# Moving one quarter of the x·dt products from the Vector engine to the Scalar engine, with their own completion semaphore

A Trainium2 kernel in raw Bass, reviewed for correctness before it was run.

## The reference

~~~python
import numpy as np
import jax
import jax.numpy as jnp
def _softmax(x, axis=-1):
    return jax.nn.softmax(x, axis=axis)
def _gelu(x):
    return jax.nn.gelu(x, approximate=True)
def _silu(x):
    return jax.nn.silu(x)
def _sigmoid(x):
    return jax.nn.sigmoid(x)
def _layernorm(x, axis=-1, eps=1e-05):
    m = jnp.mean(x, axis=axis, keepdims=True)
    v = jnp.var(x, axis=axis, keepdims=True)
    return (x - m) / jnp.sqrt(v + eps)
def _scatter_add(tgt, idx, src, axis=0):
    return tgt.at[idx].add(src)
def _segment_sum(src, seg, n):
    return jax.ops.segment_sum(src, seg, n)
kernel_name = 'mk_seq_preln_d1_jaxref_r8_6539bb'
def setup_inputs(seed: int=0):
    np.random.seed(seed)
    _w = jnp.asarray
    def _L0_attn_setup():
        import jax, jax.numpy as jnp
        import numpy as np
        D_MODEL = 128
        H = 32
        P = 64
        N = 64
        G = 8
        K = 4
        D_INNER = H * P
        CONV_DIM = D_INNER + 2 * G * N
        D_PROJ = 2 * D_INNER + 2 * G * N + H
        GROUP_SIZE = D_INNER // G
        EPS = 1e-05
        def _rmsnorm(x, w):
            var = jnp.mean(jnp.square(x), axis=-1, keepdims=True)
            return x * jax.lax.rsqrt(var + EPS) * w
        def _silu(x):
            return x * jax.nn.sigmoid(x)
        def _mamba_layer(hidden_states, norm_w, in_proj_w, conv_w, conv_b, dt_bias, A_log, D, gate_norm_w, out_proj_w):
            B_, S, _ = hidden_states.shape
            residual = hidden_states
            x = _rmsnorm(hidden_states, norm_w)
            proj = jnp.einsum('bsd,de->bse', x, in_proj_w)
            z = proj[..., :D_INNER]
            xBC = proj[..., D_INNER:D_INNER + CONV_DIM]
            dt_raw = proj[..., D_INNER + CONV_DIM:]
            xc = jnp.swapaxes(xBC, 1, 2)
            xc = jnp.pad(xc, ((0, 0), (0, 0), (K - 1, 0)))
            xc = jax.lax.conv_general_dilated(xc, conv_w[:, None, :], window_strides=(1,), padding='VALID', dimension_numbers=('NCH', 'OIH', 'NCH'), feature_group_count=CONV_DIM)
            xc = xc + conv_b[None, :, None]
            xBC = _silu(jnp.swapaxes(xc, 1, 2))
            xs = xBC[..., :D_INNER].reshape(B_, S, H, P)
            Bg = xBC[..., D_INNER:D_INNER + G * N].reshape(B_, S, G, N)
            Cg = xBC[..., D_INNER + G * N:].reshape(B_, S, G, N)
            Bh = jnp.repeat(Bg, H // G, axis=2)
            Ch = jnp.repeat(Cg, H // G, axis=2)
            dt = jax.nn.softplus(dt_raw + dt_bias)
            A = -jnp.exp(A_log)
            dA = jnp.exp(dt * A)
            def step(h, inp):
                x_t, B_t, C_t, dA_t, dt_t = inp
                h = dA_t[..., None, None] * h + (dt_t[..., None] * x_t)[..., None] * B_t[:, :, None, :]
                y_t = jnp.einsum('bhpn,bhn->bhp', h, C_t)
                return (h, y_t)
            h0 = jnp.zeros((B_, H, P, N), hidden_states.dtype)
            tm = lambda a: jnp.swapaxes(a, 0, 1)
            _, y = jax.lax.scan(step, h0, (tm(xs), tm(Bh), tm(Ch), tm(dA), tm(dt)))
            y = jnp.swapaxes(y, 0, 1)
            y = y + D[None, None, :, None] * xs
            y = y.reshape(B_, S, D_INNER)
            g = y * _silu(z)
            gg = g.reshape(B_, S, G, GROUP_SIZE)
            var = jnp.mean(jnp.square(gg), axis=-1, keepdims=True)
            g = (gg * jax.lax.rsqrt(var + EPS)).reshape(B_, S, D_INNER) * gate_norm_w
            out = jnp.einsum('bsd,de->bse', g, out_proj_w)
            return residual + out
        key = jax.random.key(seed)
        ks = jax.random.split(key, 6)
        B_, S = (1, 256)
        sc = lambda k, shape, s=0.02: jax.random.normal(k, shape, jnp.float32) * s
        return {'hidden_states': jax.random.normal(ks[0], (B_, S, D_MODEL), jnp.float32), 'norm_w': jnp.ones((D_MODEL,), jnp.float32), 'in_proj_w': sc(ks[1], (D_MODEL, D_PROJ)), 'conv_w': sc(ks[2], (CONV_DIM, K), 0.1), 'conv_b': jnp.zeros((CONV_DIM,), jnp.float32), 'dt_bias': sc(ks[3], (H,), 0.5), 'A_log': jnp.log(jnp.arange(1, H + 1, dtype=jnp.float32)), 'D': jnp.ones((H,), jnp.float32), 'gate_norm_w': jnp.ones((D_INNER,), jnp.float32), 'out_proj_w': sc(ks[4], (D_INNER, D_MODEL))}
    _L0_attn_in = _L0_attn_setup()
    def _L0_ffn_setup():
        import jax, jax.numpy as jnp
        import numpy as np
        LN_EPS = 1e-05
        def layer_norm(x, g, b):
            mu = jnp.mean(x, axis=-1, keepdims=True)
            var = jnp.mean(jnp.square(x - mu), axis=-1, keepdims=True)
            return (x - mu) * jax.lax.rsqrt(var + LN_EPS) * g + b
        def ternary_quant(w):
            scale = 1.0 / jnp.clip(jnp.mean(jnp.abs(w)), 1e-05)
            wq = jnp.clip(jnp.round(w * scale), -1.0, 1.0) / scale
            return w + jax.lax.stop_gradient(wq - w)
        key = jax.random.key(seed)
        ks = jax.random.split(key, 3)
        dim, hidden = (128, 512)
        B, S = (8, 128)
        x = jax.random.normal(ks[0], (B, S, dim), dtype=jnp.float32)
        w1 = jax.random.normal(ks[1], (hidden, dim), dtype=jnp.float32) * 0.02
        w2 = jax.random.normal(ks[2], (dim, hidden), dtype=jnp.float32) * 0.02
        return {'x': x, 'ln1_g': jnp.ones((dim,), jnp.float32), 'ln1_b': jnp.zeros((dim,), jnp.float32), 'w1': w1, 'b1': jnp.zeros((hidden,), jnp.float32), 'ln2_g': jnp.ones((hidden,), jnp.float32), 'ln2_b': jnp.zeros((hidden,), jnp.float32), 'w2': w2, 'b2': jnp.zeros((dim,), jnp.float32)}
    _L0_ffn_in = _L0_ffn_setup()
    _d = {'L0_attn_hidden_states': _L0_attn_in['hidden_states'], 'L0_attn_norm_w': _L0_attn_in['norm_w'], 'L0_attn_in_proj_w': _L0_attn_in['in_proj_w'], 'L0_attn_conv_w': _L0_attn_in['conv_w'], 'L0_attn_conv_b': _L0_attn_in['conv_b'], 'L0_attn_dt_bias': _L0_attn_in['dt_bias'], 'L0_attn_A_log': _L0_attn_in['A_log'], 'L0_attn_D': _L0_attn_in['D'], 'L0_attn_gate_norm_w': _L0_attn_in['gate_norm_w'], 'L0_attn_out_proj_w': _L0_attn_in['out_proj_w'], 'L0_ffn_ln1_g': _L0_ffn_in['ln1_g'], 'L0_ffn_ln1_b': _L0_ffn_in['ln1_b'], 'L0_ffn_w1': _L0_ffn_in['w1'], 'L0_ffn_b1': _L0_ffn_in['b1'], 'L0_ffn_ln2_g': _L0_ffn_in['ln2_g'], 'L0_ffn_ln2_b': _L0_ffn_in['ln2_b'], 'L0_ffn_w2': _L0_ffn_in['w2'], 'L0_ffn_b2': _L0_ffn_in['b2']}
    _x0 = _d['L0_attn_hidden_states']
    _d['L0_attn_hidden_states'] = jax.random.normal(jax.random.fold_in(jax.random.key(seed), 1), (8, 512, 128), dtype=_x0.dtype)
    del _x0
    return _d
def reference(L0_attn_hidden_states, L0_attn_norm_w, L0_attn_in_proj_w, L0_attn_conv_w, L0_attn_conv_b, L0_attn_dt_bias, L0_attn_A_log, L0_attn_D, L0_attn_gate_norm_w, L0_attn_out_proj_w, L0_ffn_ln1_g, L0_ffn_ln1_b, L0_ffn_w1, L0_ffn_b1, L0_ffn_ln2_g, L0_ffn_ln2_b, L0_ffn_w2, L0_ffn_b2):
    def _L0_attn_ref(hidden_states, norm_w, in_proj_w, conv_w, conv_b, dt_bias, A_log, D, gate_norm_w, out_proj_w):
        import jax, jax.numpy as jnp
        import numpy as np
        D_MODEL = 128
        H = 32
        P = 64
        N = 64
        G = 8
        K = 4
        D_INNER = H * P
        CONV_DIM = D_INNER + 2 * G * N
        D_PROJ = 2 * D_INNER + 2 * G * N + H
        GROUP_SIZE = D_INNER // G
        EPS = 1e-05
        def _rmsnorm(x, w):
            var = jnp.mean(jnp.square(x), axis=-1, keepdims=True)
            return x * jax.lax.rsqrt(var + EPS) * w
        def _silu(x):
            return x * jax.nn.sigmoid(x)
        def _mamba_layer(hidden_states, norm_w, in_proj_w, conv_w, conv_b, dt_bias, A_log, D, gate_norm_w, out_proj_w):
            B_, S, _ = hidden_states.shape
            residual = hidden_states
            x = _rmsnorm(hidden_states, norm_w)
            proj = jnp.einsum('bsd,de->bse', x, in_proj_w)
            z = proj[..., :D_INNER]
            xBC = proj[..., D_INNER:D_INNER + CONV_DIM]
            dt_raw = proj[..., D_INNER + CONV_DIM:]
            xc = jnp.swapaxes(xBC, 1, 2)
            xc = jnp.pad(xc, ((0, 0), (0, 0), (K - 1, 0)))
            xc = jax.lax.conv_general_dilated(xc, conv_w[:, None, :], window_strides=(1,), padding='VALID', dimension_numbers=('NCH', 'OIH', 'NCH'), feature_group_count=CONV_DIM)
            xc = xc + conv_b[None, :, None]
            xBC = _silu(jnp.swapaxes(xc, 1, 2))
            xs = xBC[..., :D_INNER].reshape(B_, S, H, P)
            Bg = xBC[..., D_INNER:D_INNER + G * N].reshape(B_, S, G, N)
            Cg = xBC[..., D_INNER + G * N:].reshape(B_, S, G, N)
            Bh = jnp.repeat(Bg, H // G, axis=2)
            Ch = jnp.repeat(Cg, H // G, axis=2)
            dt = jax.nn.softplus(dt_raw + dt_bias)
            A = -jnp.exp(A_log)
            dA = jnp.exp(dt * A)
            def step(h, inp):
                x_t, B_t, C_t, dA_t, dt_t = inp
                h = dA_t[..., None, None] * h + (dt_t[..., None] * x_t)[..., None] * B_t[:, :, None, :]
                y_t = jnp.einsum('bhpn,bhn->bhp', h, C_t)
                return (h, y_t)
            h0 = jnp.zeros((B_, H, P, N), hidden_states.dtype)
            tm = lambda a: jnp.swapaxes(a, 0, 1)
            _, y = jax.lax.scan(step, h0, (tm(xs), tm(Bh), tm(Ch), tm(dA), tm(dt)))
            y = jnp.swapaxes(y, 0, 1)
            y = y + D[None, None, :, None] * xs
            y = y.reshape(B_, S, D_INNER)
            g = y * _silu(z)
            gg = g.reshape(B_, S, G, GROUP_SIZE)
            var = jnp.mean(jnp.square(gg), axis=-1, keepdims=True)
            g = (gg * jax.lax.rsqrt(var + EPS)).reshape(B_, S, D_INNER) * gate_norm_w
            out = jnp.einsum('bsd,de->bse', g, out_proj_w)
            return residual + out
        return _mamba_layer(hidden_states, norm_w, in_proj_w, conv_w, conv_b, dt_bias, A_log, D, gate_norm_w, out_proj_w)
    def _L0_ffn_ref(x, ln1_g, ln1_b, w1, b1, ln2_g, ln2_b, w2, b2):
        import jax, jax.numpy as jnp
        import numpy as np
        LN_EPS = 1e-05
        def layer_norm(x, g, b):
            mu = jnp.mean(x, axis=-1, keepdims=True)
            var = jnp.mean(jnp.square(x - mu), axis=-1, keepdims=True)
            return (x - mu) * jax.lax.rsqrt(var + LN_EPS) * g + b
        def ternary_quant(w):
            scale = 1.0 / jnp.clip(jnp.mean(jnp.abs(w)), 1e-05)
            wq = jnp.clip(jnp.round(w * scale), -1.0, 1.0) / scale
            return w + jax.lax.stop_gradient(wq - w)
        h = layer_norm(x, ln1_g, ln1_b)
        h = jnp.einsum('bsd,hd->bsh', h, ternary_quant(w1)) + b1
        h = jax.nn.gelu(h, approximate=False)
        h = layer_norm(h, ln2_g, ln2_b)
        out = jnp.einsum('bsh,dh->bsd', h, ternary_quant(w2)) + b2
        return out
    x = L0_attn_hidden_states
    x = x + _L0_attn_ref(_layernorm(x, axis=-1), L0_attn_norm_w, L0_attn_in_proj_w, L0_attn_conv_w, L0_attn_conv_b, L0_attn_dt_bias, L0_attn_A_log, L0_attn_D, L0_attn_gate_norm_w, L0_attn_out_proj_w)
    x = x + _L0_ffn_ref(_layernorm(x, axis=-1), L0_ffn_ln1_g, L0_ffn_ln1_b, L0_ffn_w1, L0_ffn_b1, L0_ffn_ln2_g, L0_ffn_ln2_b, L0_ffn_w2, L0_ffn_b2)
    return x
_drawn_inputs = setup_inputs
def setup_inputs(seed=0):
    import zlib
    import numpy as np
    out = dict(_drawn_inputs(seed))
    spreads = {'L0_attn_norm_w': (1.0, 0.2),
     'L0_attn_conv_b': (0.0, 0.1),
     'L0_attn_D': (1.0, 0.2),
     'L0_attn_gate_norm_w': (1.0, 0.2),
     'L0_ffn_ln1_g': (1.0, 0.6),
     'L0_ffn_ln1_b': (0.0, 0.647),
     'L0_ffn_b1': (0.0, 0.1),
     'L0_ffn_ln2_g': (1.0, 0.563),
     'L0_ffn_ln2_b': (0.0, 0.606),
     'L0_ffn_b2': (0.0, 0.1)}
    factors = {'L0_attn_dt_bias': 28.228, 'L0_attn_A_log': 64.0}
    for name, (base, spread) in spreads.items():
        noise = np.random.default_rng([zlib.crc32(name.encode()), seed]).standard_normal(out[name].shape)
        drawn = base * np.exp(spread * noise) if base else spread * noise
        out[name] = jnp.asarray(drawn.astype(out[name].dtype))
    for name, factor in factors.items():
        out[name] = (out[name] * factor).astype(out[name].dtype)
    return out
~~~

## The kernel before

This version passed the check below.

Parts that the change does not touch are left out, as marked.

~~~python
from contextlib import ExitStack
import numpy as np
import concourse.bass as bass
from concourse import mybir
F32 = mybir.dt.float32
F32R = mybir.dt.float32r
BF16 = mybir.dt.bfloat16
ALU = mybir.AluOpType
ACT = mybir.ActivationFunctionType
AX_X = mybir.AxisListType.X
P = 128
NB, S, DM = 8, 512, 128
H, HP, G, NS, KW = 32, 64, 8, 64, 4
DI = H * HP
CH = S // P
NCH = NB * CH
UNITS, R = G // 2, 4
SLOTS = UNITS * R
TILES = 10
CONVS = 6
HID = 512
HT = HID // P
EPS = 1e-5
MAGIC = 1.5 * 2.0 ** 23
Z0, X0, B0, C0, DT0 = 0, DI, 2 * DI, 2 * DI + G * NS, 2 * DI + 2 * G * NS
DPROJ = DT0 + H
PLAN = [[2], [3, 4], [0, 1], [5]]
CONV_ORDER = [(q, t) for q in range(UNITS) for r in range(R) for t in PLAN[r]]
NCONV = len(CONV_ORDER)
def tap_numbers():
    found, n = {}, 0
    for q in range(UNITS):
        for r in range(R):
            for shift in range(1, KW):
                for t in PLAN[r]:
                    found[q, t, shift] = n
                    n += 1
    return found
TAP = tap_numbers()
NTAP = len(TAP)
LAG_SSD, LAG_M, LAG_STATE, LAG_Y, LAG_SUM, LAG_VAR, LAG_FACTOR, LAG_NORM, LAG_OUT = 4, 5, 6, 7, 8, 12, 13, 14, 15
SUM_SLOTS, QUANT_SLOTS, QUANT_END = (5, 6), (6, 7), 12
EARLY_STEPS = {12: -2, 13: -1, 14: 0}
XN_SLOT = 7
XO_SLOT = LAG_OUT
def back(b, n, lag):
    m = n - lag
    while m < 0:
        b, m = b - 1, m + SLOTS
    if isinstance(b, int) and not 0 <= b < NB:
        return None
    return b, m
def following(b):
    return None if isinstance(b, int) and b + 1 >= NB else b + 1
def misc_plan():
    plan = []
    for q in range(UNITS):
        for r in range(R):
            n = 4 * q + r
            plan.append((n, "xt", LAG_SSD, 0))
            plan.append((n, "s", LAG_STATE, 0))
            if r == 0:
                plan.append((n, "var", LAG_VAR, 0))
                plan += [(n, "cb", LAG_SSD, 0), (n, "cb", LAG_SSD, 1)]
            if r == 1:
                plan.append((n, "bt", LAG_M, 0))
                plan.append((n, "rbc", LAG_FACTOR, 0))
            if n == XO_SLOT:
                plan.append((n, "xo", SLOTS, 0))
            if n == XN_SLOT:
                plan.append((n, "xn", 0, 0))
    return plan
MISC = misc_plan()
PR_ORDER = [(0, 0), (0, 1), (1, 0), (0, 2), (1, 1), (0, 3), (1, 2), (1, 3)]
PIECE = NB * S // 4
ROOT_STEPS = (2, 10)
DT_STEPS = 16
def pr_rest_of(part, piece):
    return PR_ORDER.index((part, piece)) + 1
PROJ = [(4 * q + r, t) for q in range(UNITS) for r in range(R) for t in PLAN[r] + ["z"]]
assert len(PROJ) % 2 == 0
FIRST_BANKS = (0, 4, 1, 5, 6, 7)
# ... lines 83 to 88 left out
def build(nc, hid_in, norm_w, in_w, conv_w, conv_b, dt_bias, a_log, d_skip, gnorm_w, out_w,
          ln1_g, ln1_b, w1, b1, ln2_g, ln2_b, w2, b2, out):
    ctx = ExitStack()
    with ctx:
        def sb(name, shape, dt=F32):
            return ctx.enter_context(nc.sbuf_tensor(name, shape, dt))
        def pb(name, shape, dt=F32):
            return ctx.enter_context(nc.psum_tensor(name, shape, dt))
        def sem(name):
            return ctx.enter_context(nc.semaphore(name))
# ... lines 99 to 127 left out
        xn_dram = nc.dram_tensor("xn_scratch", (P, NCH, DM), F32, kind="Internal").ap()
        res_dram = nc.dram_tensor("residual_scratch", (P, NCH, DM), F32, kind="Internal").ap()
        x1_dram = nc.dram_tensor("x1_scratch", (P, NCH, DM), F32, kind="Internal").ap()
# ... lines 131 to 220 left out
        wo_scaled = sem("wo_scaled")
        proj_ready = sem("proj_ready")
        z_ready = sem("z_ready")
        xnt_ready = sem("xnt_ready")
        staged = sem("staged")
        res_stored = sem("res_stored")
        xn_stored = sem("xn_stored")
        res_loaded = sem("res_loaded")
        x1_stored = sem("x1_stored")
        hi_done = sem("hi_done")
        lo_done = sem("lo_done")
        acc_init = sem("acc_init")
        tap = sem("tap")
        silu_done = sem("silu_done")
        gate_done = sem("gate_done")
        cb_ready = sem("cb_ready")
        cb_copied = sem("cb_copied")
        bt_ready = sem("bt_ready")
        bt_copied = sem("bt_copied")
        xt_ready = sem("xt_ready")
        xdt_done = sem("xdt_done")
        xw_done = sem("xw_done")
        bc_ready = sem("bc_ready")
        scanned = sem("scanned")
        cdec_done = sem("cdec_done")
        pend_done = sem("pend_done")
        m_done = sem("m_done")
        s_ready = sem("s_ready")
        hstep = sem("hstep")
        hbd_done = sem("hbd_done")
        y_ready = sem("y_ready")
        skipped = sem("skipped")
        gated_done = sem("gated_done")
        sq_done = sem("sq_done")
        ssum_step = sem("ssum_step")
        var_ready = sem("var_ready")
        var_copied = sem("var_copied")
        rstd_done = sem("rstd_done")
        rexp_done = sem("rexp_done")
        rbc_ready = sem("rbc_ready")
        rbc_copied = sem("rbc_copied")
        normed = sem("normed")
        out_copied = sem("out_copied")
# ... lines 264 to 282 left out
        f_heps = sem("f_heps")
        f_hr = sem("f_hr")
        f_nrm = sem("f_nrm")
        f_nt = sem("f_nt")
        f_ntcopy = sem("f_ntcopy")
        f_mm2 = sem("f_mm2")
        f_out = sem("f_out")
        f_stored = sem("f_stored")
        b1_load = sem("b1_load")
        b_load = sem("b_load")
        q_load = sem("q_load")
        q_ones = sem("q_ones")
        q_abs = sem("q_abs")
        q_tot = sem("q_tot")
        q_step = sem("q_step")
        q_t = sem("q_t")
        q_copied = sem("q_copied")
        def after(eng, s, per, b, i):
            if isinstance(b, int) and b * per + i + 1 <= 0:
                return
            eng.wait_ge(s, b * per + (i + 1))
        def raw_t(i):
            return work[:, 1024 * i:1024 * i + 1024].rearrange("p (c d) -> p c d", d=DM)
        qw, qt = conv[:, 0:2, :], conv[:, 2:4, :]
        ones = xn_stage[:, 0, :]
        qs = xn_stage[:, 1, :]
        fx = cbs[:, :, :].rearrange("p a (c d) -> p a c d", d=DM)
        fres = gflat.rearrange("p (c d) -> p c d", d=DM)
        fxn = xdt[:, 0, :].rearrange("p (c d) -> p c d", d=DM)
        fxt = xdt[:, 1, :]
        bias1 = xdt[:, 2, :]
        bias2 = xdt[:, 3, 0:DM]
        fh = gate[:, :, :]
        fge = lm[:, :, :, :].rearrange("p (k a) b s -> p k (a b) s", k=2)
        fnt = cdec[:, :, :]
        fst = xn_stage[:, 2:4, :].rearrange("p c d -> p (c d)")
        bn_x = fst[:, 0:6 * CH].rearrange("p (c k) -> p c k", k=6)
        mv_x = fst[:, 32:32 + 2 * CH].rearrange("p (c k) -> p c k", k=2)
        ve_x, r_x = fst[:, 48:48 + CH], fst[:, 64:64 + CH]
        bn_h = fst[:, 128:128 + 6 * CH].rearrange("p (c k) -> p c k", k=6)
        mv_h = fst[:, 160:160 + 2 * CH].rearrange("p (c k) -> p c k", k=2)
        ve_h, r_h = fst[:, 176:176 + CH], fst[:, 192:192 + CH]
        h_bank, nt_bank = (bank[1], bank[2], bank[6], bank[3]), (bank[4], bank[7])
# ... lines 326 to 336 left out
        def there(i, shift):
            return not isinstance(i, int) or 0 <= i + shift < NB
        def reach(eng, s, value, per, more=0):
            if isinstance(value, int) and value * per + more <= 0:
                return
            eng.wait_ge(s, value * per + more)
        def tile_sources(q):
            found = []
# ... lines 345 to 352 left out
        NSMALL = 2 + 2 * UNITS * 4 + 4 + 4
        def misc_position(kind, n, k=0):
            return [j for j, x in enumerate(MISC) if x[0] == n and x[1] == kind][k]
        def misc_of(kind, n, k=0):
            return misc_bank[misc_position(kind, n, k) % 2][:, :]
        block = ctx.enter_context(nc.Block())
        @block.sync
        def _(sp):
# ... lines 361 to 367 left out
            with nc.allow_non_contiguous_dma(reason="small parameters"):
                sp.dma_start(dtb[:, :], dt_bias.rearrange("(o h) -> o h", o=1).broadcast_to([P, H])).then_inc(small_loaded, 16)
                sp.dma_start(alog[:, :], a_log.rearrange("(o h) -> o h", o=1).broadcast_to([P, H])).then_inc(small_loaded, 16)
                for a in range(2):
                    half = slice(HP * a, HP * a + HP)
                    for q in range(UNITS):
# ... lines 374 to 379 left out
                        sp.dma_start(dskip[half, R * q:R * q + R],
                                     d_skip.rearrange("(q a r) -> q a r", q=UNITS, a=2)[q, a:a + 1].broadcast_to([HP, R])).then_inc(small_loaded, 16)
                for t, at in ((0, DI), (1, DI + G * NS)):
                    sp.dma_start(cw[:, :, t, :], conv_w[at:at + G * NS].rearrange("(q p) k -> p q k", p=P)).then_inc(small_loaded, 16)
                    sp.dma_start(cb_bias[:, :, t], conv_b[at:at + G * NS].rearrange("(q p) -> p q", p=P)).then_inc(small_loaded, 16)
                sp.dma_start(fg1[:, :], ln1_g.rearrange("(p o) -> p o", o=1)).then_inc(small_loaded, 16)
                sp.dma_start(fb1[:, :], ln1_b.rearrange("(p o) -> p o", o=1)).then_inc(small_loaded, 16)
                sp.dma_start(fg2[:, :], ln2_g.rearrange("(t p) -> p t", p=P)).then_inc(small_loaded, 16)
                sp.dma_start(fb2[:, :], ln2_b.rearrange("(t p) -> p t", p=P)).then_inc(small_loaded, 16)
            for a in range(2):
                src = out_w.rearrange("(q a r p) d -> a p q r d", q=UNITS, a=2, r=R)[a]
                for q in range(UNITS):
                    sp.dma_start(w_out[HP * a:HP * a + HP, R * q:R * q + R, :], src[:, q]).then_inc(wo_loaded, 16)
            for i in range(4):
                sp.wait_ge(xn_done, i + 1)
# ... lines 395 to 400 left out
            def batch(b):
                if following(b) is not None:
                    sp.wait_ge(xnt_ready, b + 1)
                    sp.dma_start(xn_stage[:, :, :], xn_dram[:, bass.ds((b + 1) * CH, CH), :]).then_inc(staged, 16)
                if not (isinstance(b, int) and b == 0):
                    sp.wait_ge(x1_done, b)
                    sp.dma_start(x1_dram[:, bass.ds((b - 1) * CH, CH), :], r_stage[:, :, :]).then_inc(x1_stored, 16)
                    sp.wait_ge(x1_stored, b * 16)
                if not (isinstance(b, int) and b == NB):
                    sp.dma_start(r_stage[:, :, :], res_dram[:, bass.ds(b * CH, CH), :]).then_inc(res_loaded, 16)
            batch(0)
            with sp.Fori(1, NB - 1) as b:
# ... lines 413 to 417 left out
            def load(i, par):
                reach(sp, f_xn, i, CH, CH)
                sp.dma_start(fx[:, par, :, :], x1_dram[:, bass.ds((i + 2) * CH, CH), :]).then_inc(f_loaded[par], 16)
            def step(i, par, k):
                if there(i, 2) and not (isinstance(i, int) and i <= 1):
                    load(i, par)
            sp.wait_ge(m_done, NB * SLOTS)
            sp.wait_ge(y_ready, NB * SLOTS)
            for i in range(-2, 0):
                load(i, i % 2)
# ... lines 428 to 437 left out
        def _(gp):
# ... lines 439 to 461 left out
            for a in range(2):
                gp.wait_ge(consts, 12 + 3 * UNITS + a)
                gp.memset(blockones[HP * a:HP * a + HP, a:a + 1], 1.0).then_inc(consts, 1)
            gp.wait_ge(consts, 26)
            for i in range(4):
# ... lines 467 to 469 left out
            for q in range(UNITS):
                for t0, src in tile_sources(q):
                    n_hi += 1
                    gp.wait_ge(whi, n_hi)
                    gp.tensor_tensor(src[1](w_lo), src[0], src[1](w_hi).bitcast(F32), ALU.subtract).then_inc(wlo, 1)
            gp.wait_ge(da_part, 3)
            gp.wait_ge(da_rest, 2)
            gp.memset(da_split[0:1, :], 0.0).then_inc(da_split_done, 1)
            gp.wait_ge(pr_rest, len(PR_ORDER))
            def slot(b, n):
                q, r = divmod(n, R)
                if back(b, n, LAG_NORM) is not None:
                    bb, m = back(b, n, LAG_NORM)
                    v = m // R
                    after(gp, rbc_copied, UNITS, bb, v)
                    after(gp, sq_done, SLOTS, bb, m)
                    gp.tensor_tensor(gated[:, v % 2, m % R, :], gated[:, v % 2, m % R, :], rbs[:, :], ALU.mult).then_inc(normed, 1)
                ssd = back(b, n, LAG_M)
                if ssd is not None:
                    bb, m = ssd
                    mq, mr = divmod(m, R)
                    after(gp, xdt_done, SLOTS, bb, m)
                    after(gp, scanned, 2 * SLOTS, bb, 2 * m + 1)
                    after(gp, s_ready, SLOTS, bb, m - 2)
                    for a in range(2):
                        ldec = (lm[:, mr, a, :].rearrange("p (c i) -> p c i", c=CH)[:, 0:CH - 1, P - 1:P]
                                .broadcast_to([P, CH - 1, HP]))
                        gp.tensor_tensor(xw[:, mr % 2, :, HP * a:HP * a + HP],
                                         xdt[:, mr, :].rearrange("p (c d) -> p c d", c=CH)[:, 0:CH - 1, HP * a:HP * a + HP],
                                         ldec, ALU.mult).then_inc(xw_done, 1)
                    after(gp, cb_copied, 2 * UNITS, bb, 2 * mq + 1)
                    after(gp, xw_done, 2 * SLOTS, bb, 2 * m + 1)
                    gp.tensor_tensor(lm[:, mr, :, :], lm[:, mr, :, :], cbs[:, :, :], ALU.mult).then_inc(m_done, 1)
                yy = back(b, n, LAG_SUM)
                if yy is not None and yy[1] % R > 0:
                    bb, m = yy
                    after(gp, sq_done, SLOTS, bb, m)
                    after(gp, ssum_step, 3 * UNITS, bb, 3 * (m // R) + m % R - 2)
                    gp.tensor_tensor(ssum[:, m // R % 2, :], ssum[:, m // R % 2, :], sq[:, :], ALU.add).then_inc(ssum_step, 1)
                if r == 0 and back(b, n, LAG_VAR) is not None:
                    bb, m = back(b, n, LAG_VAR)
                    v = m // R
                    after(gp, var_copied, UNITS, bb, v)
# ... lines 513 to 544 left out
        def _(act):
# ... lines 546 to 551 left out
            for b in range(NB):
                if b == 1:
                    act.wait_ge(w2_loaded, 32)
                    act.activation(raw_w2, raw_w2, ACT.Copy, scale=nw[:, :]).then_inc(w_norm, 1)
                act.wait_ge(xn_t, b + 1)
                if b >= 2:
                    act.wait_ge(dt_mm, b - 1)
                act.activation(xn_cm[b % 2][:, :], bank[b % 2][:, :], ACT.Copy).then_inc(xn_copied, 1)
            act.wait_ge(xnt_ready, 1)
            act.activation(xn_hi[:, 0, :], bank[6][:, :], ACT.Copy).then_inc(hi_done, 1)
            act.wait_ge(dt_raw, 2)
            act.activation(wk[1], wk[0], ACT.Abs).then_inc(raw_parts, 1)
            act.wait_ge(raw_parts, 1)
            act.activation(wk[1], wk[1], ACT.Exp, scale=-1.0).then_inc(dtstep_a, 1)
            act.wait_ge(dt_aux, 2)
            act.activation(aexp[:, :, :], aexp[:, :, :], ACT.Exp).then_inc(dtstep_a, 1)
            act.wait_ge(w_loaded, 16)
            act.activation(raw_w, raw_w, ACT.Copy, scale=nw[:, :]).then_inc(w_norm, 1)
            act.wait_ge(w_norm, 2)
            for q in range(UNITS):
                for t0, src in tile_sources(q):
                    act.activation(src[1](w_hi), src[0], ACT.Copy).then_inc(whi, 1)
            act.wait_ge(wo_loaded, 16 * 2 * UNITS)
            act.wait_ge(small_loaded, NSMALL * 16)
            for k in range(SLOTS):
                act.activation(w_out[:, k, :], w_out[:, k, :], ACT.Copy, scale=gnw[:, k:k + 1]).then_inc(wo_scaled, 1)
            act.wait_ge(dtstep_v, DT_STEPS)
            act.activation(wk[4], wk[4], ACT.Exp, scale=-1.0).then_inc(dtstep_a, 1)
            act.wait_ge(dtstep_a, 3)
            act.wait_ge(xn_stored, 64)
            parts = da_split.rearrange("p (c k h) -> p c k h", k=3, h=H)
            def da_copy(k):
                act.wait_ge(da_rest, k)
                act.activation(parts[:, :, k, :], (wk[4], wk[2], wk[3])[k].rearrange("p (c h) -> p c h", h=H), ACT.Copy).then_inc(da_part, 1)
            def pr_copies(high, mid):
                if high is not None:
                    act.wait_ge(pr_scan, (high + 1) * 2 * CH)
                    act.activation(pr_parts[0:H, PIECE * high:PIECE * (high + 1)], prod[:, PIECE * high:PIECE * (high + 1)], ACT.Copy).then_inc(pr_high, 1)
                if mid is not None:
                    act.wait_ge(pr_rest, pr_rest_of(0, mid))
                    tok = slice(PIECE * mid, PIECE * (mid + 1))
                    act.activation(pr_parts[H:2 * H, tok], prod_rest[:, tok], ACT.Copy).then_inc(pr_mid, 1)
                    act.wait_ge(pr_mid, mid + 1)
                    act.activation(prod[:, tok], pr_parts[H:2 * H, tok], ACT.Copy).then_inc(pr_back, 1)
            def da_rows(i):
                act.wait_ge(da_t, i + 1)
                act.activation(da_parts[:, S * i:S * i + S], bank[6 + i % 2][0:96, 0:S // 2].bitcast(BF16), ACT.Copy).then_inc(da_copied, 1)
            da_copy(0)
            pr_copies(0, None)
# ... lines 601 to 606 left out
            def slot(b, n):
                q, r = divmod(n, R)
                real = not (isinstance(b, int) and b == NB)
                st = back(b, n, LAG_STATE + 1)
                if st is not None:
                    bb, m = st
                    after(act, hstep, 3 * SLOTS, bb, 3 * m + 2)
                    after(act, y_ready, SLOTS, bb, m - 2)
                    for a in range(2):
                        half = slice(HP * a, HP * a + HP)
                        act.activation(hbd[half, m % 2, :, half], hpk[half, m % 2, :, :], ACT.Copy).then_inc(hbd_done, 1)
                if real:
                    for t in PLAN[r]:
                        ci = CONV_ORDER.index((q, t))
                        after(act, proj_ready, NCONV, b, ci)
                        after(act, silu_done, NCONV, b, ci - 4)
                        act.activation(conv[:, ci % 4, :], tile_bank(b, n, t)[:, :], ACT.Identity,
                                       scale=cw[:, q, t, KW - 1:KW], bias=cb_bias[:, q, t:t + 1]).then_inc(acc_init, 1)
                prev = back(b, n, 1)
                if prev is not None:
                    bb, m = prev
                    pq, prr = divmod(m, R)
                    for t in PLAN[prr]:
                        i = CONV_ORDER.index((pq, t))
                        after(act, tap, NTAP, bb, TAP[pq, t, KW - 1])
                        if t == 0:
                            after(act, bt_ready, UNITS, bb, pq - 1)
                            after(act, cb_ready, 2 * UNITS, bb, 2 * (pq - 1) + 1)
                        elif t == 1:
                            after(act, cdec_done, SLOTS, bb, 4 * (pq - 2) + 3)
                        else:
                            after(act, skipped, SLOTS, bb, 4 * (pq - 2) + t - 2)
                        act.activation(chan[:, chan_of(pq, t), :], conv[:, i % 4, :], ACT.Silu).then_inc(silu_done, 1)
                yy = back(b, n, LAG_SUM)
                if yy is not None:
                    bb, m = yy
                    after(act, gated_done, SLOTS, bb, m)
                    v = m // R
                    if m % R == 0:
                        after(act, var_ready, UNITS, bb, v - 2)
                        after(act, ssum_step, 3 * UNITS, bb, 3 * v - 1)
                        dst = ssum[:, v % 2, :]
                    else:
                        after(act, ssum_step, 3 * UNITS, bb, 3 * v + m % R - 2)
                        dst = sq[:, :]
                    act.activation(dst, gated[:, v % 2, m % R, :], ACT.Square).then_inc(sq_done, 1)
                if r == 1 and back(b, n, LAG_FACTOR) is not None:
                    bb, m = back(b, n, LAG_FACTOR)
                    v = m // R
                    after(act, rstd_done, UNITS, bb, v)
                    after(act, rbc_ready, UNITS, bb, v - 1)
                    act.activation(rexp[:, :, :], rtok[:, :].unsqueeze(2).broadcast_to([P, 2 * CH, HP]), ACT.Copy).then_inc(rexp_done, 1)
                ssd = back(b, n, LAG_SSD)
                if n == XN_SLOT and following(b) is not None:
                    after(act, xnt_ready, 1, b, 1)
                    act.activation(xn_of(xn_hi, following(b)), misc_of("xn", n), ACT.Copy).then_inc(hi_done, 1)
                if n == XO_SLOT - 1 and back(b, n, SLOTS) is not None:
                    bb, _ = back(b, n, SLOTS)
                    after(act, out_step, SLOTS, bb, SLOTS - 1)
                    after(act, xo_ready, 1, bb, -1)
                    act.activation(ocm[:, :], out_bank[:, :], ACT.Copy).then_inc(out_copied, 1)
                if r == 0 and back(b, n, LAG_VAR) is not None:
                    bb, m = back(b, n, LAG_VAR)
                    v = m // R
                    after(act, var_ready, UNITS, bb, v)
                    after(act, rstd_done, UNITS, bb, v - 1)
                    act.activation(vtok[:, :], misc_of("var", n)[:, 0:2 * CH], ACT.Identity, scale=1.0 / (DI // G),
                                   bias=eps_c[:, 0:1]).then_inc(var_copied, 1)
                if r == 1 and back(b, n, LAG_M) is not None:
                    bb, m = back(b, n, LAG_M)
                    v = m // R
                    after(act, bt_ready, UNITS, bb, v)
                    after(act, s_ready, SLOTS, bb, m - 1)
                    act.activation(bt[:, :, :], misc_of("bt", n).rearrange("p (c d) -> p c d", c=CH), ACT.Copy).then_inc(bt_copied, 1)
                if ssd is not None:
                    bb, m = ssd
                    after(act, z_ready, SLOTS, bb, m)
                    after(act, gated_done, SLOTS, bb, m - 4)
                    act.activation(gate[:, m % R, :], proj_bank[proj_position(n, "z") % 2][:, :], ACT.Silu).then_inc(gate_done, 1)
                if r == 0 and ssd is not None:
                    bb, m = ssd
                    v = m // R
                    for a in range(2):
                        after(act, cb_ready, 2 * UNITS, bb, 2 * v + a)
                        after(act, m_done, SLOTS, bb, m - 1)
                        act.activation(cbs[:, a, :], misc_of("cb", n, a), ACT.Copy).then_inc(cb_copied, 1)
                if r == 1 and back(b, n, LAG_FACTOR) is not None:
                    bb, m = back(b, n, LAG_FACTOR)
                    v = m // R
                    after(act, rbc_ready, UNITS, bb, v)
                    after(act, normed, SLOTS, bb, 4 * v - 1)
                    act.activation(rbs[:, :], misc_of("rbc", n), ACT.Copy).then_inc(rbc_copied, 1)
            def step(i, par, k):
                if there(i, 0):
# ... lines 701 to 710 left out
                if there(i, 2):
                    reach(act, f_t, i, 1, 3)
                    reach(act, f_mm1, i, CH, 2 * CH)
                    act.activation(fxt, bank[0][:, :], ACT.Identity, scale=fg1[:, :], bias=fb1[:, :]).then_inc(f_tcopy, 1)
                if there(i, -2):
                    reach(act, f_out, i, 1, -1)
                    act.dma_start(out_v[bass.ds(i - 2, 1)].rearrange("b p c d -> p (b c) d"),
                                  fres[:, bass.ds((i - 2) * CH, CH), :]).then_inc(f_stored, 16)
            slot(0, 0)
            for i in range(NB):
                da_rows(i)
                if i == 0:
                    pr_copies(None, 3)
            act.wait_ge(pr_rest, len(PR_ORDER))
            for n in range(1, SLOTS):
                slot(0, n)
# ... lines 727 to 729 left out
            for b in (NB - 1, NB):
                for n in range(SLOTS):
# ... lines 732 to 736 left out
                    if (b, n) == (NB, QUANT_END):
                        for k in range(2):
                            act.wait_ge(q_t, k + 1)
                            act.activation((w1t, w2t)[k][:, :], bank[2 + k][:, :], ACT.Copy).then_inc(q_copied, 1)
                    early(step, b, n)
            act.wait_ge(xo_ready, NB)
# ... lines 743 to 745 left out
        def _(dve):
            V = nc.vector
# ... lines 748 to 852 left out
            left(0, 1)
            left(1, 0)
            products(3)
            left(0, 2)
            left(1, 1)
            left(0, 3)
            left(1, 2)
            def slot(b, n):
                q, r = divmod(n, R)
                real = not (isinstance(b, int) and b == NB)
                ssd, state, yy = back(b, n, LAG_SSD), back(b, n, LAG_STATE), back(b, n, LAG_Y)
                def scans():
                    bb, m = ssd
                    after(dve, y_ready, SLOTS, bb, m - 4)
                    for a in range(2):
                        after(dve, bc_ready, 3 * SLOTS, bb, 3 * m + a)
                        V.tensor_tensor_scan(lm[:, m % R, a, :], bc_bank[(3 * m + a) % 2][:, :], ident4[:, :], 0.0,
                                             ALU.mult, ALU.add).then_inc(scanned, 1)
                def x_times_dt():
                    bb, m = ssd
                    mq, mr = divmod(m, R)
                    after(dve, xt_ready, SLOTS, bb, m)
                    dt_b = (dt_all[:, bass.ds(bb * CH, CH), 8 * mq + mr:8 * mq + mr + 5:4]
                            .unsqueeze(3).broadcast_to([P, CH, 2, HP]))
                    V.tensor_tensor(xdt[:, mr, :].rearrange("p (c a d) -> p c a d", c=CH, a=2),
                                    misc_of("xt", n).rearrange("p (c a d) -> p c a d", c=CH, a=2),
                                    dt_b, ALU.mult).then_inc(xdt_done, 1)
                def taps(shift):
                    for t in PLAN[r]:
                        ci = CONV_ORDER.index((q, t))
                        if shift == 1:
                            after(dve, acc_init, NCONV, b, ci)
                        else:
                            after(dve, tap, NTAP, b, TAP[q, t, shift - 1])
                        V.scalar_tensor_tensor(out=conv[:, ci % 4, shift:S], in0=tile_bank(b, n, t)[:, 0:S - shift],
                                               scalar=cw[:, q, t, KW - 1 - shift:KW - shift],
                                               in1=conv[:, ci % 4, shift:S], op0=ALU.mult, op1=ALU.add).then_inc(tap, 1)
                def state_step(c):
                    bb, m = state
                    sbank = misc_of("s", n)
                    if c == 0:
                        after(dve, s_ready, SLOTS, bb, m)
                        after(dve, hbd_done, 2 * SLOTS, bb, 2 * (m - 2) + 1)
                        V.tensor_copy(hpk[:, m % 2, 0, :], sbank[:, 0:NS]).then_inc(hstep, 1)
                    else:
                        after(dve, hstep, 3 * SLOTS, bb, 3 * m + c - 1)
                        V.scalar_tensor_tensor(out=hpk[:, m % 2, c, :], in0=hpk[:, m % 2, c - 1, :],
                                               scalar=pend[:, m % R, c:c + 1], in1=sbank[:, NS * c:NS * c + NS],
                                               op0=ALU.mult, op1=ALU.add).then_inc(hstep, 1)
                def chunk_products():
                    bb, m = ssd
                    after(dve, bc_ready, 3 * SLOTS, bb, 3 * m + 2)
                    V.tensor_copy(pend[:, m % R, :].unsqueeze(2),
# ... lines 906 to 960 left out
                if n == XO_SLOT and back(b, n, SLOTS) is not None:
# ... lines 962 to 964 left out
                    xs = r_stage[:, :, :]
                    V.tensor_tensor(xs, misc_of("xo", n).rearrange("p (c d) -> p c d", d=DM), xs, ALU.add).then_inc(x1_done, 1)
            def step(i, par, k):
                def last_aggr(mv, bn, s):
# ... lines 969 to 1067 left out
        def _(pe):
            MM, TR = nc.tensor.matmul, nc.tensor.transpose
# ... lines 1070 to 1094 left out
            for i in range(NB):
                if i >= 2:
                    pe.wait_ge(pr_scan, CH * (i - 1))
                for c in range(CH):
                    at = (CH * i + c) * H
                    last = TR(bank[2 + i % 2][0:H, P * c:P * c + P], wk[4][:, at:at + H], ident)
                last.then_inc(pr_t, 1)
            pe.wait_ge(wlo, 4 * UNITS)
            pe.wait_ge(wo_scaled, SLOTS)
            def misc_free(b, n, kind, k=0):
                at = misc_position(kind, n, k)
                bb = b
                while True:
                    at -= 2
                    if at < 0:
                        at, bb = at + len(MISC), bb - 1
                        if isinstance(bb, int) and bb < 0:
                            return
                    pn, pkind, lag, pk = MISC[at]
                    who = back(bb, pn, lag) if pkind != "xn" else following(bb)
                    if who is not None:
                        break
                if pkind == "xn":
                    after(pe, lo_done, 1, who, 0)
                    return
                wb, wm = who
                if pkind == "cb":
                    after(pe, cb_copied, 2 * UNITS, wb, 2 * (wm // R) + pk)
                elif pkind == "bt":
                    after(pe, bt_copied, UNITS, wb, wm // R)
                elif pkind == "xt":
                    after(pe, xdt_done, SLOTS, wb, wm)
                elif pkind == "s":
                    after(pe, hstep, 3 * SLOTS, wb, 3 * wm + 2)
                elif pkind == "var":
                    after(pe, var_copied, UNITS, wb, wm // R)
                elif pkind == "rbc":
                    after(pe, rbc_copied, UNITS, wb, wm // R)
                elif pkind == "xo":
                    after(pe, x1_done, 1, wb, 0)
            def proj_free(b, i):
                bb = b
                while True:
                    i -= 2
                    if i < 0:
                        i, bb = i + len(PROJ), bb - 1
                        if isinstance(bb, int) and bb < 0:
                            return
                    pn, pt = PROJ[i]
                    who = back(bb, pn, LAG_SSD if pt == "z" else 0)
                    if who is not None:
                        break
                if pt == "z":
                    after(pe, gate_done, SLOTS, *who)
                else:
                    after(pe, tap, NTAP, bb, TAP[pn // R, pt, KW - 1])
            def project(b, n, t, who):
                q = n // R
                bb, m = who
                if isinstance(b, int) and b == 0 and n < R:
                    out_b = tile_bank(b, n, t)[:, :]
                else:
                    proj_free(b, proj_position(n, t))
                    out_b = proj_bank[proj_position(n, t) % 2][:, :]
# ... lines 1159 to 1164 left out
                MM(out_b, wh, lo, start=False, stop=False)
                MM(out_b, wl, hi, start=False, stop=True).then_inc(z_ready if t == "z" else proj_ready, 1)
            def spread(bb, m, k):
                i = 3 * m + k
# ... lines 1169 to 1173 left out
                if isinstance(bb, int) and (bb, m, k) == (0, 0, 0):
                    pe.wait_ge(pr_rest, len(PR_ORDER))
                first = (0, P, HP)[k]
                MM(bc_bank[i % 2][:, :], sel[:, m, first:first + P], (pr_parts if k == 2 else da_parts)[:, bass.ds(bb * S, S)],
                   start=True, stop=True).then_inc(bc_ready, 1)
            def slot(b, n):
# ... lines 1180 to 1184 left out
                if ssd is not None:
# ... lines 1186 to 1189 left out
                    for c in range(CH):
                        last = TR(misc_of("xt", n)[:, P * c:P * c + P], chan[:, chan_of(mq, 2 + mr), P * c:P * c + P], ident)
                    last.then_inc(xt_ready, 1)
                if real:
                    for t in PLAN[r]:
# ... lines 1195 to 1217 left out
                if yy is not None:
# ... lines 1219 to 1224 left out
                    for c in range(CH):
# ... lines 1226 to 1228 left out
                        for a in range(2):
                            half = slice(HP * a, HP * a + HP)
                            last = MM(y_bank[half, tok], xdt[:, mr, P * c + HP * a:P * c + HP * a + HP], lm[:, mr, a, tok],
                                      start=(c == 0), stop=True)
                    last.then_inc(y_ready, 1)
                if r == 0 and back(b, n, LAG_VAR) is not None:
                    bb, m = back(b, n, LAG_VAR)
# ... lines 1236 to 1343 left out
_INS = ["L0_attn_hidden_states", "L0_attn_norm_w", "L0_attn_in_proj_w", "L0_attn_conv_w", "L0_attn_conv_b",
# ... lines 1345 to 1347 left out
def kernel(**inputs):
# ... lines 1349 to 1353 left out
    for name in _INS:
        a = _np.ascontiguousarray(inputs[name])
        arrays[f"in_{name}"] = a
        args.append(nc.dram_tensor(f"in_{name}", a.shape, mybir.dt.from_np(a.dtype), kind="ExternalInput").ap())
    out = nc.dram_tensor("out_tokens", (NB, S, DM), F32, kind="ExternalOutput").ap()
# ... lines 1359 to 1362 left out
~~~

## The change

The change relieves the Vector engine of the `xdt` product for every head slot with `r == 3`. The Scalar engine now forms it straight from the transposed PSUM bank, as eight `ACT.Copy` activations whose per-partition `scale` is the `dt` column of one chunk and head. Completion is split over `xdt_done` (Vector, three per unit) and a new `xdt_act` (Scalar, one per unit). `xdt_there` picks the right semaphore and count for the GpSimd consumer and for the reuse of the PSUM bank.

~~~diff
--- before.py
+++ after.py
@@ -42,8 +42,9 @@
 SUM_SLOTS, QUANT_SLOTS, QUANT_END = (5, 6), (6, 7), 12
 EARLY_STEPS = {12: -2, 13: -1, 14: 0}
 XN_SLOT = 7
 XO_SLOT = LAG_OUT
+XDT_ACT = (3,)
 def back(b, n, lag):
     m = n - lag
     while m < 0:
         b, m = b - 1, m + SLOTS
@@ -238,8 +239,9 @@
         bt_ready = sem("bt_ready")
         bt_copied = sem("bt_copied")
         xt_ready = sem("xt_ready")
         xdt_done = sem("xdt_done")
+        xdt_act = sem("xdt_act")
         xw_done = sem("xw_done")
         bc_ready = sem("bc_ready")
         scanned = sem("scanned")
         cdec_done = sem("cdec_done")
@@ -300,8 +302,15 @@
         def after(eng, s, per, b, i):
             if isinstance(b, int) and b * per + i + 1 <= 0:
                 return
             eng.wait_ge(s, b * per + (i + 1))
+        def xdt_there(eng, b, m):
+            u, r = divmod(m, R)
+            if r in XDT_ACT:
+                after(eng, xdt_act, UNITS * len(XDT_ACT), b, u * len(XDT_ACT) + XDT_ACT.index(r))
+            else:
+                mine = [k for k in range(R) if k not in XDT_ACT]
+                after(eng, xdt_done, UNITS * len(mine), b, u * len(mine) + mine.index(r))
         def raw_t(i):
             return work[:, 1024 * i:1024 * i + 1024].rearrange("p (c d) -> p c d", d=DM)
         qw, qt = conv[:, 0:2, :], conv[:, 2:4, :]
         ones = xn_stage[:, 0, :]
@@ -487,9 +496,9 @@
                 ssd = back(b, n, LAG_M)
                 if ssd is not None:
                     bb, m = ssd
                     mq, mr = divmod(m, R)
-                    after(gp, xdt_done, SLOTS, bb, m)
+                    xdt_there(gp, bb, m)
                     after(gp, scanned, 2 * SLOTS, bb, 2 * m + 1)
                     after(gp, s_ready, SLOTS, bb, m - 2)
                     for a in range(2):
                         ldec = (lm[:, mr, a, :].rearrange("p (c i) -> p c i", c=CH)[:, 0:CH - 1, P - 1:P]
@@ -636,8 +645,20 @@
                             after(act, cdec_done, SLOTS, bb, 4 * (pq - 2) + 3)
                         else:
                             after(act, skipped, SLOTS, bb, 4 * (pq - 2) + t - 2)
                         act.activation(chan[:, chan_of(pq, t), :], conv[:, i % 4, :], ACT.Silu).then_inc(silu_done, 1)
+                ssd = back(b, n, LAG_SSD)
+                if ssd is not None and r in XDT_ACT:
+                    bb, m = ssd
+                    after(act, xt_ready, SLOTS, bb, m)
+                    after(act, y_ready, SLOTS, bb, m - 4)
+                    for c in range(CH):
+                        for a in range(2):
+                            at = P * c + HP * a
+                            head = 8 * (m // R) + 4 * a + r
+                            dt_h = dt_all[:, bass.ds(bb * CH + c, 1), head:head + 1].rearrange("p c h -> p (c h)")
+                            last = act.activation(xdt[:, r, at:at + HP], misc_of("xt", n)[:, at:at + HP], ACT.Copy, scale=dt_h)
+                    last.then_inc(xdt_act, 1)
                 yy = back(b, n, LAG_SUM)
                 if yy is not None:
                     bb, m = yy
                     after(act, gated_done, SLOTS, bb, m)
@@ -655,9 +676,8 @@
                     v = m // R
                     after(act, rstd_done, UNITS, bb, v)
                     after(act, rbc_ready, UNITS, bb, v - 1)
                     act.activation(rexp[:, :, :], rtok[:, :].unsqueeze(2).broadcast_to([P, 2 * CH, HP]), ACT.Copy).then_inc(rexp_done, 1)
-                ssd = back(b, n, LAG_SSD)
                 if n == XN_SLOT and following(b) is not None:
                     after(act, xnt_ready, 1, b, 1)
                     act.activation(xn_of(xn_hi, following(b)), misc_of("xn", n), ACT.Copy).then_inc(hi_done, 1)
                 if n == XO_SLOT - 1 and back(b, n, SLOTS) is not None:
@@ -870,8 +890,10 @@
                                              ALU.mult, ALU.add).then_inc(scanned, 1)
                 def x_times_dt():
                     bb, m = ssd
                     mq, mr = divmod(m, R)
+                    if mr in XDT_ACT:
+                        return
                     after(dve, xt_ready, SLOTS, bb, m)
                     dt_b = (dt_all[:, bass.ds(bb * CH, CH), 8 * mq + mr:8 * mq + mr + 5:4]
                             .unsqueeze(3).broadcast_to([P, CH, 2, HP]))
                     V.tensor_tensor(xdt[:, mr, :].rearrange("p (c a d) -> p c a d", c=CH, a=2),
@@ -1122,9 +1144,9 @@
                     after(pe, cb_copied, 2 * UNITS, wb, 2 * (wm // R) + pk)
                 elif pkind == "bt":
                     after(pe, bt_copied, UNITS, wb, wm // R)
                 elif pkind == "xt":
-                    after(pe, xdt_done, SLOTS, wb, wm)
+                    xdt_there(pe, wb, wm)
                 elif pkind == "s":
                     after(pe, hstep, 3 * SLOTS, wb, 3 * wm + 2)
                 elif pkind == "var":
                     after(pe, var_copied, UNITS, wb, wm // R)
~~~

## The check

The check is the build for the chip, then a run in the instruction-level simulator with its race detector on. The run must end, and the outputs must be finite and agree with the reference within bounds. The ways it can end:

A. it passes
B. a data race: two accesses to the same memory (SBUF, PSUM or DRAM) that nothing orders, a PSUM bank conflict among them
C. a semaphore race: a wait that different increments can meet, or an increment or clear that is not ordered with a wait and can change what the wait sees
D. deadlock or hang: instructions wait on each other for ever, whether the build finds the cycle, the simulator stops, or the run times out
E. NaN or inf turns up in an output or on the way
F. wrong values: finite, but they differ from the reference by more than the check allows
G. a read of memory that was never written or still holds another tile's data, or an access out of bounds
H. the build refuses the kernel: no space, an operand or instruction that the hardware rules do not allow, or a check of the builder such as low-precision accumulation
I. the chip stops the program with an error

## The review, before the run

**Counts.** `x_times_dt` returns early for `mr in XDT_ACT`, so `xdt_done` rises 12 times a batch, in the order m = 0, 1, 2, 4, 5, 6 and so on. `xdt_there` waits for `b*12 + u*3 + r + 1`, which matches. `xdt_act` rises once for m = 3, 7, 11, 15, and the wait is `b*4 + u + 1`. For (1, 7) that is 4 + 1 + 1 = 6: four from batch 0, then m = 3 and m = 7. Each semaphore has one incrementing engine. Both visible waits on the old numbering, in GpSimd and in `misc_free`, were converted. A stale `xdt_done` wait in the omitted lines would hang, but none is visible.

**xdt[:, 3], reads after the write.** GpSimd waits through `xdt_there(gp, bb, m)` before its `xw` products, and `m_done` follows. The `y` matmul reads `xdt` beside `lm`, and `m_done` marks that `lm` finished, so it should wait there; that wait is in omitted lines.

**xdt[:, 3], rewriting.** The Scalar engine waits `after(act, y_ready, SLOTS, bb, m - 4)`. That covers PE's read and, through `m_done`, GpSimd's read of the same slot. The later feed-forward alias `bias2 = xdt[:, 3, 0:DM]` comes after mamba. The visible SP path waits for all of `m_done` and `y_ready`.

**PSUM banks.** `MISC` has 54 entries, so parity is stable over batches. The r = 3 `xt` positions are 11, 24, 38 and 51. Their successors in the same bank are `xt` 13, `xn` 26, `xt` 40 and `xo` 53, and `misc_free` now reaches `xdt_act` for each. When `xn` or `xo` does not exist, the walk goes back two more places and finds the same `xt`. The neighbouring `s` product, which the Vector engine reads, lies in the other bank.

**Deadlock.** At slot n the new block needs `xt_ready` for n−4, from PE slot n, and `y_ready` for n−8, from PE slot n−1. The Scalar engine was already about to wait for `gated_done` of n−8, which follows that `y`. The `y_ready` wait therefore holds back nothing later that was previously free.

The tight cases are `xn` in slot 7 and `xo` in slot 15, which need this slot's `xdt` before PE may write. The old Vector product also had to follow `y_ready` of n−8 to protect `xdt`, so a PE order with `xn` or `xo` ahead of that `y` would already have failed. At (0, 7), `m - 4` is negative and only `xt_ready` is waited for. That transpose depends on slot 4's Silu and slot 6's Vector product.

**Layout and values.** `at = P*c + HP*a` matches the old `(c a d)` view. `head = 8*(m//R) + 4*a + r` matches the old slice with step 4. With a lag of 4, `r` equals `m % R`. `Copy` with a `[P, 1]` scale already appears in setup. The product is still fp32. The ScalarE page of the Trainium skill allows per-partition pointer scales and PSUM input.

**dt_all.** The Scalar engine waits for `dtstep_v` at `DT_STEPS` in setup, and for Vector `tap` increments before slot 7. The setup writes are therefore ordered before its read.

**One increment for eight activations.** Only the last activation signals. The PSUM page says ScalarE's queue is strict FIFO, and PE uses the same pattern. No earlier activation's output is read by a later one in the group.

**Moved line.** `ssd` is now computed earlier, and later uses see the same value.

**Least trust.** `dt_all[:, bass.ds(bb * CH + c, 1), head:head + 1].rearrange("p c h -> p (c h)")` deserves the least trust. It merges two size-one dimensions whose steps (32 and 1, if `dt_all` has `H` heads per row) are not contiguous. In the looped batches it also gives the scale pointer a register-held offset. The visible dynamic slices elsewhere are tensor or DMA operands, and the visible pointer scalars are static. A builder that ignores size-one steps and lowers dynamic scalar addresses accepts it. No visible line proves that.

Chances: A 0.73, B 0.06, C 0.01, D 0.06, E 0.01, F 0.02, G 0.01, H 0.09, I 0.01.

Forecast: A

## The result

The version failed with a data race.

~~~text
PsumBankConflict: PSUM bank conflict (core 0): PE WRITE(bank5) and the earlier Activation READ(bank5) both use PSUM bank 5, partitions 0-31, and nothing orders them: the earlier instruction is Activation instruction #196 and engine PE is only synchronized with Activation instructions through #186. Two engines may not access one 2048-byte PSUM bank within the same 32-partition quadrant at the same time, reads included and whether or not their bytes overlap (here partitions 0-127 on Activation and 0-63 on PE): the bank is one single-ported RAM per partition and the hardware does not arbitrate. On trn2 the NEFF runs to completion and NRT reports TRAINIUM_NC_ERROR_TYPE_PSUM_COLLISION (NRT_EXEC_COMPLETED_WITH_ERR, code 1004), a colliding read can return corrupted data and a colliding Activation or DVE write is mostly dropped; measured for every pairing of a PE write, an Activation read or write and a DVE read or write in one block, clean across quadrants and across banks. Order the two with a semaphore wait, or put them on different banks. (neuron-cc's scheduler fences such pairs, in a pass concourse does not run; Tile serializes the accesses to each PSUM bank.)
Prior Instruction I-1686 : ACT Activation out=[dt.float32@xdt_set+1984:[[2048, 128], [1, 64]]] in=[dt.float32@bank5_set+448:[[512, 128], [1, 64]], 0, dt.float32@dt_all_set+119:[[1024, 128], [1, 1]], 0] func=ActivationFunctionType.Copy  update:S[xdt_act]++1
Current Instruction I-6881 :  PE Matmult wait:S[x1_done]>=R[PE_tmp_6833] out=[dt.float32@bank5_set:[[512, 64], [1, 64]]] in=[dt.float32@xw_set:[[768, 128], [1, 64]], dt.float32@bt_set:[[512, 128], [1, 64]]] start_tensor_calc=True stop_tensor_calc=True tile_size=(128, 64) tile_position=(0, 0) 
~~~

## The repair

A later version passed the same check. Against the failing version:

~~~diff
--- before.py
+++ after.py
@@ -300,19 +300,19 @@
         q_t = sem("q_t")
         q_copied = sem("q_copied")
         def after(eng, s, per, b, i):
             if isinstance(b, int) and b * per + i + 1 <= 0:
                 return
             eng.wait_ge(s, b * per + (i + 1))
         def xdt_there(eng, b, m):
             u, r = divmod(m, R)
             if r in XDT_ACT:
-                after(eng, xdt_act, UNITS * len(XDT_ACT), b, u * len(XDT_ACT) + XDT_ACT.index(r))
+                after(eng, xdt_act, 2 * CH * UNITS * len(XDT_ACT), b, 2 * CH * (u * len(XDT_ACT) + XDT_ACT.index(r) + 1) - 1)
             else:
                 mine = [k for k in range(R) if k not in XDT_ACT]
                 after(eng, xdt_done, UNITS * len(mine), b, u * len(mine) + mine.index(r))
         def raw_t(i):
             return work[:, 1024 * i:1024 * i + 1024].rearrange("p (c d) -> p c d", d=DM)
         qw, qt = conv[:, 0:2, :], conv[:, 2:4, :]
         ones = xn_stage[:, 0, :]
         qs = xn_stage[:, 1, :]
         fx = cbs[:, :, :].rearrange("p a (c d) -> p a c d", d=DM)
@@ -650,20 +650,19 @@
                 if ssd is not None and r in XDT_ACT:
                     bb, m = ssd
                     after(act, xt_ready, SLOTS, bb, m)
                     after(act, y_ready, SLOTS, bb, m - 4)
                     for c in range(CH):
                         for a in range(2):
                             at = P * c + HP * a
                             head = 8 * (m // R) + 4 * a + r
                             dt_h = dt_all[:, bass.ds(bb * CH + c, 1), head:head + 1].rearrange("p c h -> p (c h)")
-                            last = act.activation(xdt[:, r, at:at + HP], misc_of("xt", n)[:, at:at + HP], ACT.Copy, scale=dt_h)
-                    last.then_inc(xdt_act, 1)
+                            act.activation(xdt[:, r, at:at + HP], misc_of("xt", n)[:, at:at + HP], ACT.Copy, scale=dt_h).then_inc(xdt_act, 1)
                 yy = back(b, n, LAG_SUM)
                 if yy is not None:
                     bb, m = yy
                     after(act, gated_done, SLOTS, bb, m)
                     v = m // R
                     if m % R == 0:
                         after(act, var_ready, UNITS, bb, v - 2)
                         after(act, ssum_step, 3 * UNITS, bb, 3 * v - 1)
                         dst = ssum[:, v % 2, :]
@@ -1147,18 +1146,19 @@
                 elif pkind == "xt":
                     xdt_there(pe, wb, wm)
                 elif pkind == "s":
                     after(pe, hstep, 3 * SLOTS, wb, 3 * wm + 2)
                 elif pkind == "var":
                     after(pe, var_copied, UNITS, wb, wm // R)
                 elif pkind == "rbc":
                     after(pe, rbc_copied, UNITS, wb, wm // R)
                 elif pkind == "xo":
+                    xdt_there(pe, bb, pn - LAG_SSD)
                     after(pe, x1_done, 1, wb, 0)
             def proj_free(b, i):
                 bb = b
                 while True:
                     i -= 2
                     if i < 0:
                         i, bb = i + len(PROJ), bb - 1
                         if isinstance(bb, int) and bb < 0:
                             return
~~~

## Which parts matter

Each of these was run through the same check:

- only the part of the repair at lines 309 to 309 (from `after(eng, xdt_act, UNITS * len(XDT_ACT), b, u * len(XDT_ACT) + XDT_AC`) of the failing version: deadlocked ("DeadlockException: Deadlock detected! / simulate(): machine quiescent with 22 timeline(s) still parked — deadlock: /   core 0 I-1494: parked on SemWait { wait: SyncWait { sync_type: semaphore, id: 143, ant_name: Some("xnt_ready"), wait_mode: sem_ge_imm, wait_value: Some(2), wait_reg: None }, receive_overhead_ns: 8 }")
- only the part of the repair at lines 659 to 660 (from `last = act.activation(xdt[:, r, at:at + HP], misc_of("xt", n)[:, at:at`) of the failing version: failed with a data race, as before
- only the part of the repair at lines 1156 to 1156 (from `after(pe, x1_done, 1, wb, 0)`) of the failing version: passed the check

## Why

The fault is an empty wait in `misc_free`, reached only in the first trip of the batch loop. The misc banks alternate by position in `MISC`, which has 54 entries. Position 51 is the `xt` of slot 15, position 53 is `xo`, and both fall in the odd bank. The next user of that bank is position 1 of the following batch, the `s` of slot 0.

The tool's message fits this place. The earlier read has offset 119 in `dt_all`, which is 3·32 + 23. That gives batch 0, chunk 3 and head 23, so m = 11, which the Scalar engine handles in slot 15 of batch 0. It is the eighth activation of its group, the one carrying `xdt_act`. The later instruction multiplies `xw` by `bt`, so it is an `s` product. It waits on `x1_done` against a register, and of the PE lines shown only the `xo` arm of `misc_free` issues that wait. Position 1 is the only place whose predecessor in the bank is `xo`.

When PE asks whether position 1 of batch b is free, the walk goes to position 53 with `bb` = b−1. It then computes `who = back(bb, pn, lag)` with pn 15 and lag 16, which gives (b−2, 15). `back` returns None only under `if isinstance(b, int) and not 0 <= b < NB:`. In the loop b is a register, so the walk accepts an `xo` that batch 0 never had. It issues `after(pe, x1_done, 1, wb, 0)`, whose value is (b−2)+1. For b = 1 that is 0, which is always met. The walk stops there and never reaches the `xt` at position 51, whose arm would have waited for `xdt_act`. PE may therefore write bank 5 while the Scalar engine still reads slot 15's `xt`.

In later trips the `xo` of batch b−1 exists. Its own `misc_free` reaches position 51 and waits for `xdt_act`, provided the left-out PE code calls `misc_free` there.

The empty wait is older than the change. Earlier, the reader of that `xt` was the Vector engine, and the version passed, so some other wait, direct or by way of another engine, ordered PE after the Vector engine's read. A candidate is the `hstep` wait for the `s` at position 52, but the Vector order within the slot is left out. Moving the read to the Scalar engine removed that accidental cover. PE was then synchronised only through Activation instruction #186, while the read is #196.

The curing line is `xdt_there(pe, bb, pn - LAG_SSD)` in the `xo` arm, and on its own it passed the check. With the failing version's counts it waits for 4(b−1) + 3, which is 3 for b = 1: the groups m = 3, 7 and 11 of batch 0. This is a real ordering, so it is a cure and does not merely quiet the checker.

The other two parts change the counting from one increment per group to eight, and they belong together. With all of the repair the same wait is 32(b−1) + 24. The increments alone, at lines 659 to 660, still raced. The wait values alone, at line 309, deadlocked. In code order the Scalar engine finishes the eight activations for m = 3 in slot 7 and then waits for `xnt_ready`, with b + 2 = 2. On PE, the `xn` write of that slot follows `xt` 24 in the bank, so `misc_free` first waits for 8 increments of `xdt_act` where only one was made. That PE never raises `xnt_ready` is a reading: the PE lines are left out, and the message names no engine for I-1494.

The evidence does not settle whether eight increments per group are of any use. The check does not need them. The two counting parts together without the `xo` line were not run.

## On a chip

Yes, if the two accesses meet in time. The tool message and the Trainium skill's PSUM page both say that a TensorE write against a ScalarE read in one bank and quadrant is not arbitrated, so the read can return wrong data, here in `xdt`, and the run ends with status 1004. Nothing shown says how often they would overlap.

## The review in hindsight

The review found the right table and positions, then closed the suspicion with: "When `xn` or `xo` does not exist, the walk goes back two more places and finds the same `xt`." That holds only where b is a Python integer. `back` returns None under `if isinstance(b, int) and not 0 <= b < NB:`, so inside `with sp.Fori(1, NB - 1) as b:` and its counterparts a register b never yields None.

The review did not walk from position 1 of batch 1 back to position 53. That would have given (b−2, 15) and `after(pe, x1_done, 1, wb, 0)` with value b−1 = 0 in the first trip, which is a wait on nothing. The lines of `MISC`, `back`, `after` and `misc_free` that give this were visible; PE's batch loop, its `s` product and its order within a slot were left out, so the empty wait could be found but not that nothing else covered the read.

It named only the bank users that directly follow an `xt` of the r = 3 slots. It did not name the writer that comes next when the listed successor, `xo`, is absent in batch 0, or work out that writer's wait value. The least-trusted place it named, the `dt_h` scale pointer, built here, and the later version keeps it and passed.

## What to carry to other kernels

When a read of a shared PSUM bank moves to another engine, recompute for each next writer which wait covers that engine. An order that held by way of the old engine's other semaphores may be lost with the move. Where a helper drops nonexistent predecessors only for integer trip numbers, work out its wait values for the first trip of the register loop. A value of zero there means no wait at all. Changing how often a semaphore is raised needs the increments and the wait values changed together; the wait values changed alone deadlocked here.
